# A change to a kernel

A Trainium2 kernel in raw Bass. Each change is traced through the code before it is run; then its result is given, and at the end why.

## The inputs

From the reference program:

~~~python
kernel_name = 'mk_dlrm_tower_d1_rec_r8_60fe41'
~~~

The reference program's inputs, by name, type and shape:

~~~text
dense_ctx: float32 [512, 16]
ids: int32 [512, 32]
tbl_0: float32 [12500, 64]
tbl_1: float32 [12500, 64]
tbl_2: float32 [12500, 64]
tbl_3: float32 [125000, 64]
tbl_4: float32 [1000, 64]
tbl_5: float32 [12500, 64]
tbl_6: float32 [1250, 64]
tbl_7: float32 [1000, 64]
tbl_8: float32 [1250, 64]
tbl_9: float32 [1250, 64]
tbl_10: float32 [12500, 64]
tbl_11: float32 [1000, 64]
tbl_12: float32 [1250, 64]
tbl_13: float32 [125000, 64]
tbl_14: float32 [125000, 64]
tbl_15: float32 [1000, 64]
tbl_16: float32 [1000, 64]
tbl_17: float32 [12500, 64]
tbl_18: float32 [12500, 64]
tbl_19: float32 [1000, 64]
tbl_20: float32 [12500, 64]
tbl_21: float32 [1000, 64]
tbl_22: float32 [1250, 64]
tbl_23: float32 [1000, 64]
tbl_24: float32 [1250, 64]
tbl_25: float32 [1250, 64]
tbl_26: float32 [1250, 64]
tbl_27: float32 [1000, 64]
tbl_28: float32 [1000, 64]
tbl_29: float32 [1250, 64]
tbl_30: float32 [1000, 64]
tbl_31: float32 [1000, 64]
W_top1: float32 [272, 512]
b_top1: float32 [512]
W_top2: float32 [512, 256]
b_top2: float32 [256]
W_top3: float32 [256, 1]
L0_rec_kernel: float32 [64, 496, 64]
L0_rec_W: float32 [256, 496]
L0_rec_b: float32 [256]
~~~

## The kernel

This version passes the check below.

~~~python
from contextlib import ExitStack
import concourse.bass as bass
from concourse import mybir
FIELDS, DIM = 32, 64
PAIRS = FIELDS * (FIELDS - 1) // 2
PAIR_SPLIT = 4
PBLOCK = PAIRS // PAIR_SPLIT
BATCH, ROWS = 512, 128
TILES = BATCH // ROWS
STEPS = TILES // 2
D1, CTX, H1, H2 = 256, 16, 512, 256
SPLIT_FROM = 20
PREPS = FIELDS // 2
WHOLE_PREPS = SPLIT_FROM // 2
SLOT_PREPS = (PREPS - WHOLE_PREPS) // 2
ACT_SHARE = 0.42
POOL_UNITS = (20, 23, 26, 29, 32, 35, 38, 41)
POOL_LEVELS = (32, 16, 8)
POOL_LAG = 5
KCHUNK = 32 * DIM
ROWS_LAG = 1
RAW_BUFFERS = 3
def first_column(j):
    return (j // 2) * (j // 2 - 1) * DIM if j % 2 == 0 else (j // 2) ** 2 * DIM
def first_split_column(j):
    return (j * (j - 1) - SPLIT_FROM * (SPLIT_FROM - 1)) // 2 * DIM
KCOLS = first_column(SPLIT_FROM + 1)
KCHUNKS = -(-KCOLS // KCHUNK)
SPLIT_COLS = first_split_column(FIELDS)
def cut_units():
    units = []
    for j in range(1, FIELDS):
        parts = 1 if j <= 16 else 2 if j < FIELDS - 2 else 3
        edges = [j * c // parts for c in range(parts + 1)]
        units += [(j, a, b - a) for a, b in zip(edges, edges[1:])]
    return units
UNITS_OF = cut_units()
UNITS = len(UNITS_OF)
SEED = 2 * UNITS
T_BUFFERS = 3
PRODUCT_BUFFERS = 6
assert UNITS % T_BUFFERS == 0 and UNITS % PRODUCT_BUFFERS == 0
TAIL_STAGES = 5
TAIL_AFTER = (14, 20, 26, 32, 38)
def act_pairs(u):
    return 0 if u in POOL_UNITS else max(1, round(UNITS_OF[u][2] * ACT_SHARE))
def sums_behind(u):
    own = [u - 1] if u > 1 and u - 1 not in POOL_UNITS else []
    pooled = [u - POOL_LAG] if u - POOL_LAG in POOL_UNITS else []
    return own + pooled + ([u] if u == UNITS - 1 else [])
DVE_ORDER = [v for u in range(UNITS) for v in sums_behind(u)]
ACT_ORDER = [u for u in range(UNITS) if u not in POOL_UNITS]
assert sorted(DVE_ORDER) == list(range(1, UNITS)) and POOL_LAG < PRODUCT_BUFFERS
def summed(order, u):
    if u < 0:
        return summed(order, u + UNITS) - len(order)
    while u >= 0 and u not in order:
        u -= 1
    return order.index(u) + 1 if u >= 0 else 0
def prep_begun_by(u):
    prep = UNITS_OF[u][0] // 2
    return prep if u == 0 or UNITS_OF[u - 1][0] // 2 != prep else None
def last_unit(prep):
    return max(u for u, (j, *_) in enumerate(UNITS_OF) if j // 2 <= prep)
def slot_free(prep):
    if prep in (0, 1):
        return last_unit(WHOLE_PREPS - 2 + prep) + 1 - UNITS
    if prep in (WHOLE_PREPS, WHOLE_PREPS + 1):
        return last_unit(PREPS - 2 + prep - WHOLE_PREPS) + 1 - UNITS
    return last_unit(prep - 2) + 1
SPLIT_BEFORE = {6 + 2 * (j - SPLIT_FROM): j for j in range(SPLIT_FROM, FIELDS)}
def build(nc, tables, ids, k_cols, k_twice, w_pairs, b_pairs, ctx_t, w1, b1, w2, b2, w3, y):
    f32, f32r, i32 = mybir.dt.float32, mybir.dt.float32r, mybir.dt.int32
    ALU, ACT, AX = mybir.AluOpType, mybir.ActivationFunctionType, mybir.AxisListType
    ctx = ExitStack()
    with ctx:
        def sb(name, shape, dt=f32):
            return ctx.enter_context(nc.sbuf_tensor(name, shape, dt))
        def sem(name):
            return ctx.enter_context(nc.semaphore(name))
        k_sb = sb("k_sb", [128, KCOLS])
        ids_sb = sb("ids_sb", [ROWS, TILES + 1, FIELDS], i32)
        rows_id = [sb(f"rows_id{h}", [ROWS, FIELDS], i32) for h in range(2)]
        emb = [sb(f"emb{h}", [ROWS, FIELDS * DIM]) for h in range(2)]
        emb_parts = [[sb(f"emb_parts{s}{p}", [128, 2, ROWS], f32r) for p in range(2)] for s in range(2)]
        k_raw = [sb(f"k_raw{r}", [128, (FIELDS - 1) * DIM]) for r in range(RAW_BUFFERS)]
        k_split = sb("k_split", [128, SPLIT_COLS], f32r)
        emb_t = [[sb(f"emb_t{s}{p}", [128, ROWS]) for p in range(2)] for s in range(2)]
        product = [sb(f"product{g}", [ROWS, 16, DIM]) for g in range(PRODUCT_BUFFERS)]
        pij = [sb(f"pij{h}", [ROWS, PAIRS]) for h in range(2)]
        pij_t = sb("pij_t", [PBLOCK, PAIR_SPLIT, ROWS])
        z_t = sb("z_t", [128, D1 // 128, ROWS])
        h1_t = sb("h1_t", [128, H1 // 128, ROWS])
        h2_t = sb("h2_t", [128, H2 // 128, ROWS])
        y_row = sb("y_row", [1, ROWS + BATCH])
        ident = sb("ident", [128, 128])
        w_pairs_sb = sb("w_pairs_sb", [PBLOCK, PAIR_SPLIT, D1])
        b_pairs_sb = sb("b_pairs_sb", [128, D1 // 128])
        ctx_sb = sb("ctx_sb", [CTX, ROWS + BATCH])
        w1z_sb = sb("w1z_sb", [128, D1 // 128, H1])
        w1c_sb = sb("w1c_sb", [CTX, H1])
        b1_sb = sb("b1_sb", [128, H1 // 128])
        w2_sb = sb("w2_sb", [128, H1 // 128, H2])
        b2_sb = sb("b2_sb", [128, H2 // 128])
        w3_sb = sb("w3_sb", [128, H2 // 128])
        t_ps = [ctx.enter_context(nc.psum_tensor(f"t_ps{p}", [ROWS, 16, DIM], f32))
                for p in range(T_BUFFERS)]
        emb_ps = ctx.enter_context(nc.psum_tensor("emb_ps", [128, 512], f32))
        tail_ps = ctx.enter_context(nc.psum_tensor("tail_ps", [128, 512], f32))
        ids_loaded = sem("ids_loaded")
        ids_copied = sem("ids_copied")
        gathered = [[sem(f"gathered{h}_{m}") for m in range(FIELDS // 2)] for h in range(2)]
        k_loaded = [sem(f"k_loaded{c}") for c in range(KCHUNKS)]
        raw_loaded = [sem(f"raw_loaded{r}") for r in range(RAW_BUFFERS)]
        k_hi_ready = sem("k_hi_ready")
        k_split_ready = sem("k_split_ready")
        emb_hi_ready = sem("emb_hi_ready")
        pool_added = sem("pool_added")
        weights_loaded = sem("weights_loaded")
        zeroed = sem("zeroed")
        ident_ready = sem("ident_ready")
        emb_in_psum = sem("emb_in_psum")
        emb_copied = sem("emb_copied")
        rows_doubled = [sem(f"rows_doubled{s}") for s in range(2)]
        t_ready = sem("t_ready")
        product_ready = sem("product_ready")
        act_summed = sem("act_summed")
        dve_summed = sem("dve_summed")
        tail_mm = sem("tail_mm")
        tail_out = sem("tail_out")
        y_stored = sem("y_stored")
        gathers_begun = sem("gathers_begun")
        WEIGHTS = [(w_pairs_sb[:, :, :], w_pairs), (b_pairs_sb[:, :], b_pairs),
                   (w1z_sb[:, :, :], w1[0:D1, :].rearrange("(c p) o -> p c o", p=128)),
                   (ctx_sb[:, :], ctx_t), (w1c_sb[:, :], w1[D1:D1 + CTX, :]), (b1_sb[:, :], b1),
                   (w2_sb[:, :, :], w2.rearrange("(c p) o -> p c o", p=128)),
                   (b2_sb[:, :], b2), (w3_sb[:, :], w3)]
        block = ctx.enter_context(nc.Block())
        @block.sync
        def _(sp):
            sp.dma_start(ids_sb[:, 0:TILES, :], ids.rearrange("(t b) f -> b t f", b=ROWS)).then_inc(ids_loaded, 16)
            for c in range(KCHUNKS):
                if c >= 1:
                    sp.wait_ge(gathered[0][c - 1], 32)
                cols = slice(c * KCHUNK, min((c + 1) * KCHUNK, KCOLS))
                sp.dma_start(k_sb[:, cols], k_cols[:, cols]).then_inc(k_loaded[c], 16)
            sp.wait_ge(gathered[0][FIELDS // 2 - 4], 32)
            for to, of in WEIGHTS:
                sp.dma_start(to, of).then_inc(weights_loaded, 16)
            with sp.Fori(0, STEPS) as step:
                for h in range(2):
                    for prep in range(WHOLE_PREPS, PREPS):
                        slot, before = prep % 2, (prep - WHOLE_PREPS) // 2
                        sp.wait_ge(emb_copied, SEED + (step * 2 + h) * PREPS + prep + 1)
                        for p in range(2):
                            own, other = slice(p * DIM, (p + 1) * DIM), slice((1 - p) * DIM, (2 - p) * DIM)
                            parts = emb_parts[slot][p]
                            sp.dma_start(parts[other, :, :].bitcast(f32), parts[own, :, :].bitcast(f32))\
                              .then_inc(rows_doubled[slot], 16)
            sp.wait_ge(tail_out, SEED + (TILES + 1) * TAIL_STAGES)
            sp.dma_start(y, y_row[:, ROWS:ROWS + BATCH]).then_inc(y_stored, 16)
            sp.wait_ge(y_stored, 16)
        @block.gpsimd
        def _(pool):
            pool.memset(ident[:, :], 0.0).then_inc(ident_ready, 1)
            pool.wait_ge(ident_ready, 1)
            pool.affine_select(out=ident[:, :], in_=ident[:, :], compare_op=ALU.not_equal, fill=1.0,
                               base=0, pattern=[[-1, 128]], channel_multiplier=1).then_inc(ident_ready, 1)
            pool.wait_ge(ids_loaded, 16)
            def begin_gathers(step, h):
                pool.wait_ge(product_ready, SEED + (step * 2 + h - 1) * UNITS)
                pool.tensor_copy(rows_id[h][:, :], ids_sb[:, bass.ds(step * 2 + h, 1), :]
                                 if not isinstance(step, int) else ids_sb[:, step * 2 + h, :])\
                    .then_inc(ids_copied, 1)
                pool.wait_ge(ids_copied, step * 2 + h + 1)
                pool.sem_inc(gathers_begun, 1)
            def gather(h, fields):
                for f in fields:
                    pool.indirect_dma_start(
                        emb[h][:, f * DIM:(f + 1) * DIM], None, tables[f],
                        bass.IndirectOffsetOnAxis(rows_id[h][:, f:f + 1], 0),
                    ).then_inc(gathered[h][f // 2], 16)
            def add_products(step, h, u):
                tile, n = step * 2 + h, UNITS_OF[u][2]
                pool.wait_ge(product_ready, SEED + tile * UNITS + u + 1)
                for c, left in enumerate(POOL_LEVELS):
                    begun = (tile * len(POOL_UNITS) + POOL_UNITS.index(u)) * len(POOL_LEVELS) + c
                    terms = product[u % PRODUCT_BUFFERS]
                    if c > 0:
                        pool.wait_ge(pool_added, begun)
                    pool.tensor_tensor(terms[:, 0:n, 0:left], terms[:, 0:n, 0:left],
                                       terms[:, 0:n, left:2 * left], ALU.add).then_inc(pool_added, 1)
            begin_gathers(0, 0)
            gather(0, range(FIELDS))
            share = FIELDS // len(POOL_UNITS)
            with pool.Fori(0, STEPS) as step:
                for h in range(2):
                    if h == 0:
                        begin_gathers(step, 1)
                        for c, u in enumerate(POOL_UNITS):
                            gather(1, range(c * share, (c + 1) * share))
                            add_products(step, h, u)
                    else:
                        with pool.If(step < STEPS - 1):
                            begin_gathers(step + 1, 0)
                        for c, u in enumerate(POOL_UNITS):
                            with pool.If(step < STEPS - 1):
                                gather(0, range(c * share, (c + 1) * share))
                            add_products(step, h, u)
        @block.tensor
        def _(pe):
            pe.wait_ge(ident_ready, 2)
            pe.wait_ge(zeroed, 5)
            def transpose_rows(step, h, prep):
                pe.wait_ge(emb_copied, SEED + (step * 2 + h) * PREPS + prep)
                pe.wait_ge(gathered[h][prep], (step + 1) * 32)
                rows = emb[h][:, 2 * prep * DIM:(2 * prep + 2) * DIM]
                pe.transpose(emb_ps[:, 0:ROWS], rows, ident[:, :]).then_inc(emb_in_psum, 1)
            def tail(tile, before, stage):
                pe.wait_ge(tail_out, SEED + tile * TAIL_STAGES + stage)
                if stage == 0:
                    pe.wait_ge(dve_summed, SEED + tile * len(DVE_ORDER))
                    pe.wait_ge(act_summed, SEED + tile * len(ACT_ORDER))
                    for c in range(PAIR_SPLIT):
                        done = pe.transpose(tail_ps[0:PBLOCK, c * ROWS:(c + 1) * ROWS],
                                            pij[before][:, c * PBLOCK:(c + 1) * PBLOCK], ident[:, :])
                if stage == 1:
                    pe.wait_ge(weights_loaded, 16 * len(WEIGHTS))
                    for o in range(D1 // 128):
                        for c in range(PAIR_SPLIT):
                            done = pe.matmul(tail_ps[:, o * ROWS:(o + 1) * ROWS],
                                             w_pairs_sb[:, c, o * 128:(o + 1) * 128], pij_t[:, c, :],
                                             start=c == 0, stop=c == PAIR_SPLIT - 1)
                if stage == 2:
                    for o in range(H1 // 128):
                        for c in range(D1 // 128):
                            pe.matmul(tail_ps[:, o * ROWS:(o + 1) * ROWS],
                                      w1z_sb[:, c, o * 128:(o + 1) * 128], z_t[:, c, :],
                                      start=c == 0, stop=False)
                        done = pe.matmul(tail_ps[:, o * ROWS:(o + 1) * ROWS],
                                         w1c_sb[:, o * 128:(o + 1) * 128],
                                         ctx_sb[:, bass.ds(tile * ROWS, ROWS)],
                                         start=False, stop=True)
                if stage == 3:
                    for o in range(H2 // 128):
                        for c in range(H1 // 128):
                            done = pe.matmul(tail_ps[:, o * ROWS:(o + 1) * ROWS],
                                             w2_sb[:, c, o * 128:(o + 1) * 128], h1_t[:, c, :],
                                             start=c == 0, stop=c == H1 // 128 - 1)
                if stage == 4:
                    for c in range(H2 // 128):
                        done = pe.matmul(tail_ps[0:1, 0:ROWS], w3_sb[:, c:c + 1], h2_t[:, c, :],
                                         start=c == 0, stop=c == H2 // 128 - 1)
                done.then_inc(tail_mm, 1)
            with pe.Fori(0, STEPS) as step:
                for h in range(2):
                    transpose_rows(step, h, 0)
                    for u, (j, i0, n) in enumerate(UNITS_OF):
                        prep = prep_begun_by(u)
                        if prep is not None:
                            if prep + 1 < PREPS:
                                transpose_rows(step, h, prep + 1)
                            if prep < WHOLE_PREPS:
                                pe.wait_ge(emb_copied, SEED + (step * 2 + h) * PREPS + prep + 1)
                            else:
                                doubled = (step * 2 + h) * SLOT_PREPS + (prep - WHOLE_PREPS) // 2 + 1
                                pe.wait_ge(rows_doubled[prep % 2], doubled * 32)
                        pe.wait_ge(product_ready, SEED + (step * 2 + h) * UNITS + u + 1 - T_BUFFERS)
                        banks = [(a, min(8, n - a)) for a in range(0, n, 8)]
                        if j < SPLIT_FROM:
                            at = first_column(j) + i0 * DIM
                            for c in range(at // KCHUNK, (at + n * DIM - 1) // KCHUNK + 1):
                                pe.wait_ge(k_loaded[c], 16)
                            for a, w in banks:
                                done = pe.matmul(t_ps[u % T_BUFFERS][:, a:a + w, :],
                                                 emb_t[j // 2 % 2][j % 2][:, :],
                                                 k_sb[:, at + a * DIM:at + (a + w) * DIM],
                                                 start=True, stop=True)
                        else:
                            at = first_split_column(j) + i0 * DIM
                            pe.wait_ge(k_split_ready, j - SPLIT_FROM + 1)
                            for part in range(2):
                                for a, w in banks:
                                    done = pe.matmul(t_ps[u % T_BUFFERS][:, a:a + w, :],
                                                     emb_parts[j // 2 % 2][j % 2][:, part, :],
                                                     k_split[:, at + a * DIM:at + (a + w) * DIM],
                                                     start=part == 0, stop=part == 1)
                        done.then_inc(t_ready, 1)
                        if u in TAIL_AFTER:
                            tail(step * 2 + h, 1 - h, TAIL_AFTER.index(u))
            for stage in range(TAIL_STAGES):
                tail(TILES, 1, stage)
        @block.vector
        def _(dve):
            for s in range(2):
                for p in range(2):
                    dve.memset(emb_t[s][p][(1 - p) * DIM:(2 - p) * DIM, :], 0.0).then_inc(zeroed, 1)
            dve.memset(pij[1][:, :], 0.0).then_inc(zeroed, 1)
            def sum_products(step, h, u):
                j, i0, n = UNITS_OF[u]
                tile, n = step * 2 + h, n - act_pairs(u)
                terms = product[u % PRODUCT_BUFFERS][:, 0:n, :]
                if u in POOL_UNITS:
                    done = (tile * len(POOL_UNITS) + POOL_UNITS.index(u) + 1) * len(POOL_LEVELS)
                    dve.wait_ge(pool_added, done)
                    terms = product[u % PRODUCT_BUFFERS][:, 0:n, 0:POOL_LEVELS[-1]]
                dve.wait_ge(product_ready, SEED + tile * UNITS + u + 1)
                q = j * (j - 1) // 2 + i0
                dve.tensor_reduce(pij[h][:, q:q + n], terms, AX.X, ALU.add).then_inc(dve_summed, 1)
            def split_kernel(j):
                c, at = j - SPLIT_FROM, first_split_column(j)
                dve.wait_ge(k_hi_ready, c + 1)
                low = k_split[DIM:2 * DIM, at:at + j * DIM]
                dve.tensor_tensor(low, k_raw[c % RAW_BUFFERS][DIM:2 * DIM, 0:j * DIM],
                                  low.bitcast(f32), ALU.subtract).then_inc(k_split_ready, 1)
            def split_rows(step, h, prep):
                dve.wait_ge(emb_hi_ready, (step * 2 + h) * (PREPS - WHOLE_PREPS) + prep - WHOLE_PREPS + 1)
                for p in range(2):
                    parts, own = emb_parts[prep % 2][p], slice(p * DIM, (p + 1) * DIM)
                    done = dve.tensor_tensor(parts[own, 1, :], emb_ps[own, 0:ROWS],
                                             parts[own, 0, :].bitcast(f32), ALU.subtract)
                done.then_inc(emb_copied, 1)
            with dve.Fori(0, STEPS) as step:
                for h in range(2):
                    dve.wait_ge(tail_mm, SEED + (step * 2 + h - 1) * TAIL_STAGES + 1)
                    for u, (j, i0, n) in enumerate(UNITS_OF):
                        if h == 0 and i0 == 0 and j - 1 in SPLIT_BEFORE:
                            with dve.If(step < 1):
                                split_kernel(SPLIT_BEFORE[j - 1])
                        tile, before = step * 2 + h, u - PRODUCT_BUFFERS
                        dve.wait_ge(t_ready, SEED + tile * UNITS + u + 1)
                        dve.wait_ge(act_summed, SEED + tile * len(ACT_ORDER) + summed(ACT_ORDER, before))
                        dve.wait_ge(dve_summed, SEED + tile * len(DVE_ORDER) + summed(DVE_ORDER, before))
                        dve.tensor_tensor(
                            product[u % PRODUCT_BUFFERS][:, 0:n, :], t_ps[u % T_BUFFERS][:, 0:n, :],
                            emb[h][:, i0 * DIM:(i0 + n) * DIM].rearrange("p (i e) -> p i e", e=DIM),
                            ALU.mult).then_inc(product_ready, 1)
                        prep = prep_begun_by(u - ROWS_LAG) if u >= ROWS_LAG else None
                        if prep is not None and WHOLE_PREPS <= prep + 1 < PREPS:
                            split_rows(step, h, prep + 1)
                        for v in sums_behind(u):
                            sum_products(step, h, v)
        @block.scalar
        def _(act):
            for s in (product_ready, act_summed, dve_summed, t_ready, emb_copied, tail_mm, tail_out):
                act.nop().then_inc(s, SEED)
            def copy_rows(step, h, prep):
                tile = step * 2 + h
                act.wait_ge(emb_in_psum, tile * PREPS + prep + 1)
                act.wait_ge(t_ready, SEED + tile * UNITS + slot_free(prep))
                for p in range(2):
                    own = slice(p * DIM, (p + 1) * DIM)
                    to = emb_t[prep % 2][p][own, :] if prep < WHOLE_PREPS else emb_parts[prep % 2][p][own, 0, :]
                    done = act.copy(to, emb_ps[own, 0:ROWS])
                done.then_inc(emb_copied if prep < WHOLE_PREPS else emb_hi_ready, 1)
            def load_raw(c):
                at, cols = first_split_column(SPLIT_FROM + c), (SPLIT_FROM + c) * DIM
                act.dma_start(k_raw[c % RAW_BUFFERS][:, 0:cols], k_twice[:, at:at + cols])\
                   .then_inc(raw_loaded[c % RAW_BUFFERS], 16)
            def split_kernel(j):
                c, at = j - SPLIT_FROM, first_split_column(j)
                act.wait_ge(raw_loaded[c % RAW_BUFFERS], 16 * (c // RAW_BUFFERS + 1))
                act.copy(k_split[:, at:at + j * DIM], k_raw[c % RAW_BUFFERS][:, 0:j * DIM]).then_inc(k_hi_ready, 1)
                if c >= 1 and j + RAW_BUFFERS - 1 < FIELDS:
                    act.wait_ge(k_split_ready, c)
                    load_raw(c + RAW_BUFFERS - 1)
            def sum_products(step, h, u):
                j, i0, n = UNITS_OF[u]
                act.wait_ge(product_ready, SEED + (step * 2 + h) * UNITS + u + 1)
                q = j * (j - 1) // 2 + i0
                for i in range(n - act_pairs(u), n):
                    terms = product[u % PRODUCT_BUFFERS][:, i, :]
                    done = act.activation(terms, terms, ACT.Copy, accum_out=pij[h][:, q + i:q + i + 1])
                done.then_inc(act_summed, 1)
            for c in range(RAW_BUFFERS):
                load_raw(c)
            def tail(tile, stage):
                act.wait_ge(tail_mm, SEED + tile * TAIL_STAGES + stage + 1)
                if stage == 0:
                    done = act.copy(pij_t[:, :, :].rearrange("q c b -> q (c b)"), tail_ps[0:PBLOCK, :])
                if stage == 1:
                    act.wait_ge(weights_loaded, 16 * len(WEIGHTS))
                    for o in range(D1 // 128):
                        done = act.activation(z_t[:, o, :], tail_ps[:, o * ROWS:(o + 1) * ROWS],
                                              ACT.Identity, bias=b_pairs_sb[:, o:o + 1])
                if stage == 2:
                    for o in range(H1 // 128):
                        done = act.activation(h1_t[:, o, :], tail_ps[:, o * ROWS:(o + 1) * ROWS],
                                              ACT.Relu, bias=b1_sb[:, o:o + 1])
                if stage == 3:
                    for o in range(H2 // 128):
                        done = act.activation(h2_t[:, o, :], tail_ps[:, o * ROWS:(o + 1) * ROWS],
                                              ACT.Relu, bias=b2_sb[:, o:o + 1])
                if stage == 4:
                    done = act.copy(y_row[:, bass.ds(tile * ROWS, ROWS)] if not isinstance(tile, int) else
                                    y_row[:, tile * ROWS:(tile + 1) * ROWS], tail_ps[0:1, 0:ROWS])
                done.then_inc(tail_out, 1)
            with act.Fori(0, STEPS) as step:
                for h in range(2):
                    copy_rows(step, h, 0)
                    for u, (j, i0, n) in enumerate(UNITS_OF):
                        prep = prep_begun_by(u)
                        if h == 0 and i0 == 0 and j in SPLIT_BEFORE:
                            with act.If(step < 1):
                                split_kernel(SPLIT_BEFORE[j])
                        if prep is not None and prep + 1 < PREPS:
                            copy_rows(step, h, prep + 1)
                        if u not in POOL_UNITS:
                            sum_products(step, h, u)
                        if u in TAIL_AFTER:
                            tail(step * 2 + h, TAIL_AFTER.index(u))
            for stage in range(TAIL_STAGES):
                tail(TILES, stage)
def kernel(dense_ctx, ids, W_top1, b_top1, W_top2, b_top2, W_top3, L0_rec_kernel, L0_rec_W, L0_rec_b,
           **tbl):
    import numpy as np
    import concourse.bacc as bacc
    from concourse.bass_utils import run_bass_kernel_spmd
    def columns(v):
        return np.ascontiguousarray(np.asarray(v).reshape(-1, 128).T)
    i, j = np.triu_indices(FIELDS, k=1)
    number = {(int(a), int(b)): p for p, (a, b) in enumerate(zip(i, j))}
    order = [number[a, b] for b in range(FIELDS) for a in range(b)]
    kern = np.asarray(L0_rec_kernel)[:, order, :].reshape(DIM, PAIRS * DIM)
    k_cols = np.zeros((128, KCOLS), kern.dtype)
    for f in range(1, SPLIT_FROM):
        at, q, half = first_column(f), f * (f - 1) // 2 * DIM, f % 2 * DIM
        k_cols[half:half + DIM, at:at + f * DIM] = kern[:, q:q + f * DIM]
    k_twice = np.concatenate([kern[:, SPLIT_FROM * (SPLIT_FROM - 1) // 2 * DIM:]] * 2)
    w_pairs = np.asarray(L0_rec_W)[:, order].T.reshape(PAIR_SPLIT, PBLOCK, D1).transpose(1, 0, 2)
    ctx_t = np.zeros((CTX, ROWS + BATCH), np.asarray(dense_ctx).dtype)
    ctx_t[:, ROWS:] = np.asarray(dense_ctx).T
    arrays = {f"tbl_{f}": np.asarray(tbl[f"tbl_{f}"]) for f in range(FIELDS)}
    arrays |= {
        "ids": np.asarray(ids), "k_cols": k_cols, "k_twice": k_twice, "w_pairs": np.ascontiguousarray(w_pairs),
        "b_pairs": columns(L0_rec_b), "ctx_t": ctx_t,
        "w1": np.asarray(W_top1), "b1": columns(b_top1), "w2": np.asarray(W_top2),
        "b2": columns(b_top2), "w3": columns(W_top3),
    }
    nc = bacc.Bacc("TRN2", target_bir_lowering=False, num_devices=1)
    given = {name: nc.dram_tensor(name, a.shape, mybir.dt.from_np(a.dtype), kind="ExternalInput").ap()
             for name, a in arrays.items()}
    y = nc.dram_tensor("y", (1, BATCH), mybir.dt.float32, kind="ExternalOutput").ap()
    tables = [given.pop(f"tbl_{f}") for f in range(FIELDS)]
    build(nc, tables, *given.values(), y)
    got = run_bass_kernel_spmd(nc, [arrays], core_ids=[0])
    return got.results[0]["y"].reshape(BATCH, 1)
~~~

## The check

Each version is built for the chip and then run in the instruction-level simulator with its race detector on. The run must end, and the outputs must be finite and agree with the reference within bounds. A version can fail by a data race, a semaphore race, a deadlock, NaN or inf, wrong values, a read of memory that it has not written, or a refusal by the build. The simulator fills memory that was never written with NaN and refuses most reads of bytes that still belong to an earlier tile.

## Change 1, to the kernel above

~~~diff
--- before.py
+++ after.py
@@ -9,12 +9,14 @@
 TILES = BATCH // ROWS
 STEPS = TILES // 2
 D1, CTX, H1, H2 = 256, 16, 512, 256
-SPLIT_FROM = 20
+SPLIT_FROM = 26
 PREPS = FIELDS // 2
 WHOLE_PREPS = SPLIT_FROM // 2
 SLOT_PREPS = (PREPS - WHOLE_PREPS) // 2
 ACT_SHARE = 0.42
-POOL_UNITS = (20, 23, 26, 29, 32, 35, 38, 41)
+POOL_UNITS = ()
+GATHERS = 4
+GATHER_AT = (0, 1, 2, 3, 4, 5, 6, 7)
 POOL_LEVELS = (32, 16, 8)
 POOL_LAG = 5
 KCHUNK = 32 * DIM
@@ -38,7 +40,7 @@
 UNITS = len(UNITS_OF)
 SEED = 2 * UNITS
 T_BUFFERS = 3
-PRODUCT_BUFFERS = 6
+PRODUCT_BUFFERS = 8
 assert UNITS % T_BUFFERS == 0 and UNITS % PRODUCT_BUFFERS == 0
 TAIL_STAGES = 5
 TAIL_AFTER = (14, 20, 26, 32, 38)
@@ -192,20 +194,22 @@
                                        terms[:, 0:n, left:2 * left], ALU.add).then_inc(pool_added, 1)
             begin_gathers(0, 0)
             gather(0, range(FIELDS))
-            share = FIELDS // len(POOL_UNITS)
             with pool.Fori(0, STEPS) as step:
                 for h in range(2):
                     if h == 0:
                         begin_gathers(step, 1)
-                        for c, u in enumerate(POOL_UNITS):
-                            gather(1, range(c * share, (c + 1) * share))
-                            add_products(step, h, u)
                     else:
                         with pool.If(step < STEPS - 1):
                             begin_gathers(step + 1, 0)
-                        for c, u in enumerate(POOL_UNITS):
-                            with pool.If(step < STEPS - 1):
-                                gather(0, range(c * share, (c + 1) * share))
+                    for u in range(UNITS):
+                        if u in GATHER_AT:
+                            c = GATHER_AT.index(u) * GATHERS
+                            if h == 0:
+                                gather(1, range(c, c + GATHERS))
+                            else:
+                                with pool.If(step < STEPS - 1):
+                                    gather(0, range(c, c + GATHERS))
+                        if u in POOL_UNITS:
                             add_products(step, h, u)
         @block.tensor
         def _(pe):
~~~

### Trace

1. The diff, in order.
 - `SPLIT_FROM` 20 to 26: moves `WHOLE_PREPS`, `SLOT_PREPS`, `KCOLS`, `KCHUNKS`, `SPLIT_COLS`, `slot_free`, `SPLIT_BEFORE`, and the sizes of `k_sb` and `k_split`.
 - `POOL_UNITS` emptied, `GATHERS` and `GATHER_AT` added: touches `act_pairs`, `sums_behind`, `DVE_ORDER`, `ACT_ORDER`, `pool_added`.
 - `PRODUCT_BUFFERS` 6 to 8: `product` slots and `before = u - PRODUCT_BUFFERS`.
 - Pool loop: `share` removed, gathers issued at units 0 to 7, `add_products` only for units in `POOL_UNITS`; touches `emb`, `gathered`, `rows_id`.

2. Constants. Units: j=1..16 give 16, j=17..29 give 26, j=30,31 give 6, so `UNITS` is 48; 48%3 and 48%8 are 0, so the asserts hold. `WHOLE_PREPS`=13, now odd, and `SLOT_PREPS`=(16-13)//2=1. `KCOLS`=13²·64=10816, `KCHUNKS`=6. `SPLIT_COLS`=(992-650)/2·64=10944.

3. Space per partition. `k_sb` goes from 25600 to 43264 bytes, `k_split` from 78336 to 43776, `product` from 24576 to 32768. The net change is -8704 bytes, so the total shrinks.

4. Do the layouts of `k_cols` and `k_sb` still agree? `first_column(24)`=132·64 and ends at 156·64; `first_column(25)`=144·64 and ends at 169·64=10816, exactly `KCOLS`. Even fields use partitions 0-63 and odd ones 64-127, and `emb_t` has the other half zeroed. The host fills f in 1..25 from the same formulas, so every column that a matmul reads is loaded. The last chunk waits on `gathered[0][4]`, which the opening gathers raise.

5. Kernel splitting. `SPLIT_BEFORE` is {6:26, 8:27, 10:28, 12:29, 14:30, 16:31}. ScalarE splits at j in those keys, VectorE at j-1, up to j=17 whose first unit has `i0 == 0`. `load_raw` gives c=0,1,2 up front, then c=1,2,3 load 3,4,5, each after `act.wait_ge(k_split_ready, c)`. That covers all six. The first PE use is at j=26 with wait 1, and the last wait is 6. This closes.

6. VectorE sums with no pool units. `sums_behind(u)` gives u-1 for u≥2 and also 47 at u=47, so `DVE_ORDER` is 1..47 and the assert holds. Unit 0 has n=1 and `act_pairs` 1, so ScalarE takes it whole. `ACT_ORDER` is 0..47. With eight slots, unit u waits for `summed(..., u-8)` on both semaphores; at u=0 the index -8 wraps to unit 40 of the previous tile, the last user of slot 0. The reuse is ordered.

7. Gathers. For h=0 `begin_gathers(step, 1)` waits `product_ready` ≥ SEED+2·step·48, so the previous odd tile's reads of `emb[1]` have ended; for h=1 the matching wait covers tile 2·step. Units 0..7 issue four fields each, 32 in all, and `rows_id` is copied before them behind `ids_copied`. Losing the `add_products` waits between gathers removes only pacing, since the whole buffer is free after `begin_gathers`. This closes. No other line uses `share`.

8. `slot_free` with 13 whole preps. `slot_free(0)` uses `last_unit(11)`, yet `emb_t[0]` is last used by prep 12. Can prep 0 of the next tile overwrite it early? `copy_rows` first waits `emb_in_psum` for that tile's prep 0 transpose, which PE issues after all 48 units of the previous tile. The Trainium skill (TensorE) states that matmuls start and complete in program order, so those reads are finished. The same argument covers PE's reads for prep 13 using `last_unit(14)` where prep 15 is the last user of slot 1. Closed for PE's reads.

9. Now the doubling DMAs. SyncE runs `for prep in range(WHOLE_PREPS, PREPS)`, that is 13, 14, 15, with `slot = prep % 2`: slots 1, 0, 1. Each prep issues two DMAs, +32 on `rows_doubled[slot]`. So slot 1 receives 64 per tile and slot 0 receives 32.

10. PE waits on `doubled = (step * 2 + h) * SLOT_PREPS + (prep - WHOLE_PREPS) // 2 + 1`, times 32, with `SLOT_PREPS`=1. Does this count match both slots?
 - Slot 0, prep 14: tile t waits (t+1)·32, and t+1 pairs of DMAs have been issued. Exact.
 - Slot 1, tile 0: prep 13 waits 32, prep 15 waits 64. Exact.
 - Slot 1, tile 1: prep 13 waits (1+0+1)·32=64. Tile 0 has already left 64. The right value would be 96.
 - Tile 1, prep 15 waits 96, where 128 would be due. In tile 3, prep 13 waits 128 with 192 already there.
 In the passing code six split preps gave three per slot, and `SLOT_PREPS` was exact.

11. Does another wait order the PE read of tile 1, prep 13? At its first unit (j=26) PE first runs `transpose_rows(step, h, 14)`, which waits `emb_copied` to SEED+16+14. That count means `split_rows` for prep 13 has written the own halves. The same count only releases SyncE's DMA `parts[other, :, :] <- parts[own, :, :]`. `k_split_ready` and `product_ready` do not depend on that DMA. So matmuls reading `emb_parts[1][j % 2][:, part, :]` over all 128 partitions, the other half included, run beside the DMA that writes that half. The fixed DMA cost of about 2 µs in the Trainium skill (DMA) makes the overlap likely as well as unordered.

12. Later consequences: prep 15's ScalarE copy into the own rows waits for `emb_in_psum` and for `t_ready` of prep 13's last unit, and neither covers the prep 13 DMA, so it is unordered with that DMA's read too. Stale rows could then give wrong values. These all follow from the same early wait.

13. Weighing. Space, gathers, product slots and splitting hold. The slot 1 wait is short on every schedule from tile 1 on, leaving the PE read and the DMA write of `emb_parts[1]` with no order. No wait asks for more than arrives, so no hang is expected. The forecast is a data race on `emb_parts[1]`.

Verdict before the run: it fails with a data race (chance of passing: 3 in 100).

### Result

The version failed with a data race.

~~~text
RaceCondition: Single-core race (core 0)
READ(emb_parts10) without proper synchronization with prior op WRITE(emb_parts10) that updates rows_doubled1 to 80, but this READ only waited on rows_doubled1 >= 64. The prior op is SDMA packets on HWDGE queue of SP (qSPDynamicHW) engines 0,1,2,3,4,5,6,7,8,9,10,11,12,13,14,15 (#22 on engine 0).
Prior Instruction I-105 :  SP DMACopy wait:S[emb_copied]>=R[SP_tmp_102] out=[dt.float32@emb_parts10_set+16384:[[256, 64], [1, 256]]] in=[dt.float32@emb_parts10_set:[[256, 64], [1, 256]]] queue=qSPDynamicHW mode=Copy oob_is_err=True cce_op=AluOpType.bypass single_packet=False ant_dge_precooked=False  update:S[rows_doubled1]+=16
Current Instruction I-1368 :  PE Matmult wait:S[k_split_ready]>=1 out=[dt.float32@t_ps1_set:[[1024, 128], [1, 512]]] in=[dt.float32r@k_split_set:[[10944, 128], [1, 512]], dt.float32r@emb_parts10_set:[[256, 128], [1, 128]]] start_tensor_calc=True stop_tensor_calc=False tile_size=(128, 128) tile_position=(0, 0) 
~~~

## Trying a fix

Steps 9 to 11 found this fault. I-105 writes emb_parts10 and takes rows_doubled1 to 80, the first of tile 1's prep 13 pair. I-1368 waited only for 64, because `SLOT_PREPS` is 1 where slot 1 needs 2. `slot_free` carries the same parity slip.

~~~diff
--- before.py
+++ after.py
@@ -13,5 +13,5 @@
 PREPS = FIELDS // 2
 WHOLE_PREPS = SPLIT_FROM // 2
-SLOT_PREPS = (PREPS - WHOLE_PREPS) // 2
+SLOT_PREPS = [sum(prep % 2 == s for prep in range(WHOLE_PREPS, PREPS)) for s in range(2)]
 ACT_SHARE = 0.42
 POOL_UNITS = ()
@@ -67,7 +67,7 @@
 def slot_free(prep):
     if prep in (0, 1):
-        return last_unit(WHOLE_PREPS - 2 + prep) + 1 - UNITS
+        return last_unit(WHOLE_PREPS - 1 - (WHOLE_PREPS - 1 - prep) % 2) + 1 - UNITS
     if prep in (WHOLE_PREPS, WHOLE_PREPS + 1):
-        return last_unit(PREPS - 2 + prep - WHOLE_PREPS) + 1 - UNITS
+        return last_unit(PREPS - 1 - (PREPS - 1 - prep) % 2) + 1 - UNITS
     return last_unit(prep - 2) + 1
 SPLIT_BEFORE = {6 + 2 * (j - SPLIT_FROM): j for j in range(SPLIT_FROM, FIELDS)}
@@ -268,5 +268,5 @@
                                 pe.wait_ge(emb_copied, SEED + (step * 2 + h) * PREPS + prep + 1)
                             else:
-                                doubled = (step * 2 + h) * SLOT_PREPS + (prep - WHOLE_PREPS) // 2 + 1
+                                doubled = (step * 2 + h) * SLOT_PREPS[prep % 2] + (prep - WHOLE_PREPS) // 2 + 1
                                 pe.wait_ge(rows_doubled[prep % 2], doubled * 32)
                         pe.wait_ge(product_ready, SEED + (step * 2 + h) * UNITS + u + 1 - T_BUFFERS)
~~~

`SLOT_PREPS` becomes [1, 2], so tile 1 waits for 96 and 128 on slot 1 and 64 on slot 0, exactly what its DMAs bring. `slot_free` now names preps 12, 11, 15 and 14 as the last users, all in the previous tile, so no wait can close a cycle. No buffer grows. The remaining risk is a fault in the later tiles that the early stop hid; the eight product slots and the unpaced gathers recount cleanly. Chance of passing: 90 in 100.

The patched version passed the check.

The run confirms that per-slot counts clear the reported race, with every other gather, product and split wait passing in the simulator; the patched version was not run on a chip. The patch cures the fault and gives up no part of the change, since each wait now asks only for the doublings that it needs. No run tested the two changed `slot_free` lines alone: with the doubling waits exact, PE order already protects that reuse, so they are not shown necessary.

## Why change 1 failed

The rule that decides the case is that, of the values a wait on a DMA's semaphore can name, only the DMA's full completion count says that its data has landed. The Trainium skill on DMA states it, and the message reports a wait that stopped short of the count. A wait that an earlier tile's count already satisfies says nothing of this tile's DMAs.

Before the change, six split preps gave three to each slot, so the floor division was exact and each tile's wait was fresh. A chip could be harmed: the matmul could use the half-rows left by tile 0.

The trace in hindsight. Step 10 decided it, and step 11 ruled out another ordering. The message's 80 against 64 confirms both, down to the buffer and j=26.

Step 12's further fault, prep 15's copy beside the prep 13 DMA, is absent from the patched version, because PE there waits 96 in tile 1 before the matmuls whose `t_ready` releases that copy. Its harm in the failing version was not run to. The pass supports the closures on gathers, product slots and kernel splitting in the simulator. Step 8's closure was not tested by it, because the patched version changed those `slot_free` indices.

To carry over. When a split point changes in a kernel with alternating slots, recount per slot how many semaphore increments each tile makes. A floor-divided per-slot constant is exact for every slot only while the slots get equal shares, so test the second tile's wait against what the first one left.
